# A change to a kernel

A Trainium2 kernel in raw Bass. Each change is traced through the code before it is run; then its result is given, and at the end why.

## The inputs

From the reference program:

~~~python
kernel_name = 'mk_decoder_postln_d1_seqx_r4_3c8a14'
~~~

The reference program's inputs, by name, type and shape:

~~~text
x: float32 [16, 128, 256]
ctx_1024: float32 [16, 128, 256]
L0_attn_wq: float32 [16, 256, 16]
L0_attn_bq: float32 [16, 1, 16]
L0_attn_wk: float32 [16, 256, 16]
L0_attn_bk: float32 [16, 1, 16]
L0_attn_wv: float32 [16, 256, 16]
L0_attn_bv: float32 [16, 1, 16]
L0_attn_wo: float32 [256, 256]
L0_attn_bo: float32 [256]
L0_xattn_w: float32 [256]
L0_xattn_u: float32 [256]
L0_ffn_Wg: float32 [8, 256]
L0_ffn_W1: float32 [8, 256, 1024]
L0_ffn_b1: float32 [8, 1024]
L0_ffn_W2: float32 [8, 1024, 256]
L0_ffn_b2: float32 [8, 256]
~~~

## The kernel

This version passes the check below. Parts that the changes do not touch are left out, as marked.

~~~python
from contextlib import ExitStack
import concourse.bass as bass
from concourse import mybir
F32 = mybir.dt.float32
F32R = mybir.dt.float32r
F16 = mybir.dt.float16
BF16 = mybir.dt.bfloat16
ALU = mybir.AluOpType
ACT = mybir.ActivationFunctionType
AX_X = mybir.AxisListType.X
P = 128
EPS = 1e-5
def decoder_layer(nc, x, ctx_in, wq, wk, wv, wo, cols, bv, bo, wg, w1, b1, w2, b2, out):
    B, S, D = x.shape
    E, _, F = w1.shape
    H = 16
    DH = D // H
    C = D // P
    HC = H // C
    HQ = HC // 2
    FC = F // P
    PAIR = 2
    BLK = 4
    NPAIR = B // PAIR
    NBLK = B // BLK
    TOK = BLK * S
    VW = DH + 1
    QUADS = PAIR * C * 2
    UNITS = PAIR * C
    SC = 4
    SLOTS = FC + BLK
    STEPS = SC * SLOTS
    RING = 4
    PIECES = 4
    PW = C * F // PIECES
    assert S == P and C == 2 and DH == 16 and TOK == 512 and E == 2 * SC
    with ExitStack() as ctx:
        def sb(name, shape, dt=F32):
            return ctx.enter_context(nc.sbuf_tensor(name, shape, dt))
        def sem(name):
            return ctx.enter_context(nc.semaphore(name))
        ident = sb("ident", [P, P])
        head_mask = sb("head_mask", [P, HC])
# ... lines 44 to 55 left out
        wg_hi = sb("wg_hi", [P, C, P], F32R)
        wg_lo = sb("wg_lo", [P, C, P], F32R)
        b1_all = sb("b1_all", [P, E * FC])
        b2_raw = sb("b2_raw", [E, D])
        b2_hi = sb("b2_hi", [E, D], F32R)
        b2_lo = sb("b2_lo", [E, D], F32R)
# ... lines 62 to 64 left out
        ctx_sb = sb("ctx_sb", [P, PAIR, D])
        x_bo = sb("x_bo", [P, PAIR, D])
        xt_hi = sb("xt_hi", [P, C, PAIR * S], F32R)
        xt_lo = sb("xt_lo", [P, C, PAIR * S], F32R)
# ... lines 69 to 79 stand in the diff
        v_lo = sb("v_lo", [P, PAIR, H, VW], BF16)
        neg_max = sb("neg_max", [P, QUADS, HQ])
        probs = sb("probs", [P, 2, 2, HQ, S])
        pt_hi = sb("pt_hi", [P, 2, HQ, S], F16)
# ... lines 84 to 89 left out
        spare = sb("spare", [P, 5])
        var_eps = sb("var_eps", [P, 3, BLK])
        rstd = sb("rstd", [P, 3, BLK])
        y1t = sb("y1t", [P, C, PAIR, S])
        ctx_t = sb("ctx_t", [P, C, PAIR, S])
        exp_k = sb("exp_k", [P, C, PAIR, S])
        exp_uk = sb("exp_uk", [P, C, PAIR, S])
        inc_a = sb("inc_a", [P, C, PAIR, S])
        inc_b = sb("inc_b", [P, C, PAIR, S])
        x2 = sb("x2", [P, BLK, D])
        x2t_hi = sb("x2t_hi", [P, C, TOK], F32R)
        x2t_lo = sb("x2t_lo", [P, C, TOK], F32R)
        logits = sb("logits", [P, BLK, E])
        route_exps = sb("route_exps", [P, BLK, E])
# ... lines 104 to 109 stand in the diff
        w1_hi = sb("w1_hi", [P, C * F], F32R)
        w1_lo = sb("w1_lo", [P, C * F], F32R)
        w2_hi = sb("w2_hi", [P, C * F], F32R)
        w2_lo = sb("w2_lo", [P, C * F], F32R)
# ... lines 114 to 116 left out
        acc = sb("acc", [P, BLK, D])
        w1h = w1_hi[:].rearrange("p (c f) -> p c f", c=C)
        w1l = w1_lo[:].rearrange("p (c f) -> p c f", c=C)
        w2h = w2_hi[:].rearrange("p (c d) -> p c d", c=FC)
        w2l = w2_lo[:].rearrange("p (c d) -> p c d", c=FC)
# ... lines 122 to 131 stand in the diff
        def by_chunk(t):
            return t[:].rearrange("p (c n) -> p c n", c=C)
        def by_head(t):
            return t[:].rearrange("p (h t) -> p h t", h=HQ)
        def by_tile(t):
            return t[:].rearrange("p (j d) -> p j d", j=PAIR)
# ... lines 138 to 158 left out
        k_rest_ready = sem("k_rest_ready")
        kd_ready = sem("kd_ready")
        v_step = sem("v_step")
        scores_ps = sem("scores_ps")
# ... lines 163 to 185 left out
        xa_step = sem("xa_step")
        mix_a_ready = sem("mix_a_ready")
        mix_ready = sem("mix_ready")
        x2_ps = sem("x2_ps")
        ln2_step = sem("ln2_step")
        ln2_eps = sem("ln2_eps")
        ln2_rstd = sem("ln2_rstd")
        x2_ready = sem("x2_ready")
        x2t_ps = sem("x2t_ps")
        x2t_hi_ready = sem("x2t_hi_ready")
        x2t_ready = sem("x2t_ready")
        logits_t_ps = sem("logits_t_ps")
        logits_t_ready = sem("logits_t_ready")
        logits_ps = sem("logits_ps")
# ... lines 200 to 210 stand in the diff
        out_ready = sem("out_ready")
        stored = sem("stored")
        w1_loaded = sem("w1_loaded")
        w2_loaded = sem("w2_loaded")
        w1_hi_ready = sem("w1_hi_ready")
        w1_ready = sem("w1_ready")
        w2_hi_ready = sem("w2_hi_ready")
        w2_ready = sem("w2_ready")
        up_done = sem("up_done")
        gelu_done = sem("gelu_done")
        h_hi_ready = sem("h_hi_ready")
        h_ready = sem("h_ready")
        down_done = sem("down_done")
        added = sem("added")
# ... lines 225 to 227 left out
        def _(sp):
            def load_pair(p):
                sp.wait_ge(y1_sum, p)
                sp.dma_start(x_in[:], x[bass.ds(PAIR * p, PAIR)].rearrange("j s d -> s j d")).then_inc(x_loaded, 16)
                sp.wait_ge(ctx_t_ps, p)
# ... lines 233 to 247 stand in the diff
                             w.rearrange("(c p) d -> p c d", p=P)).then_inc(proj_loaded, 16)
            sp.dma_start(bqk[:], cols[:, 0:2, :]).then_inc(consts_loaded, 16)
            sp.dma_start(wu[:], cols[:, 2:4, :]).then_inc(consts_loaded, 16)
            sp.dma_start(bv_all[:], bv.rearrange("(a d) -> a d", a=1).to_broadcast([P, D])).then_inc(consts_loaded, 16)
            sp.dma_start(bo_all[:], bo.rearrange("(a d) -> a d", a=1).to_broadcast([P, D])).then_inc(consts_loaded, 16)
            for c in range(C):
                sp.dma_start(wg_raw[:, c, :], wg[c]).then_inc(consts_loaded, 16)
            sp.dma_start(b1_all[:], b1).then_inc(consts_loaded, 16)
            sp.dma_start(b2_raw[:], b2).then_inc(consts_loaded, 16)
            sp.dma_start(ctx_sb[:], ctx_in[0:PAIR].rearrange("j s d -> s j d")).then_inc(ctx_loaded, 16)
            load_w1(0, 0)
# ... lines 259 to 277 stand in the diff
                nc.tensor.matmul(ps, hi, rhs_hi, start=first, stop=False)
                nc.tensor.matmul(ps, hi, rhs_lo, start=False, stop=False)
                return nc.tensor.matmul(ps, lo, rhs_hi, start=False, stop=last)
            def project(ps, which, c):
                for kc in range(C):
                    cols = slice(c * P, (c + 1) * P)
                    mm = product(ps, proj_hi[:, which, kc, cols], proj_lo[:, which, kc, cols],
                                 xt_hi[:, kc, :], xt_lo[:, kc, :], kc == 0, kc == C - 1)
                return mm
            def project_rows(ps, which, j):
                for kc in range(C):
                    rows = slice(j * S, (j + 1) * S)
# ... lines 290 to 292 left out
            def turn(dst, src):
                for c in range(C):
                    for j in range(PAIR):
                        mm = nc.tensor.transpose(dst[:, c, j * S:(j + 1) * S], src[:, j, c * P:(c + 1) * P], ident[:])
                return mm
            def scores(p, u):
# ... lines 299 to 301 left out
                rows = slice(j * S, (j + 1) * S)
                if u == 2:
                    pe.wait_ge(att_ready, UNITS * p + 2)
                for i in range(2):
                    if u % 2:
# ... lines 307 to 313 stand in the diff
                    pe.wait_ge(probs_ready, QUADS * p + (g + 1))
                    for h in range(HQ):
                        mm = nc.tensor.transpose(by_head(bank[2 + i])[:, h, :], probs[:, u % 2, i, h, :], ident[:])
                    mm.then_inc(pt_ps, 1)
# ... lines 318 to 336 left out
            def attend(p, s):
                if s == X_STEP:
                    pe.wait_ge(x_loaded, 16 * (p + 1))
                    turn(by_chunk(bank[0]), x_in).then_inc(xt_ps, 1)
                if s == QK_STEP:
                    pe.wait_ge(xt_ready, p + 1)
                    project(by_chunk(bank[1])[:, 0, :], 0, 0)
                    project(by_chunk(bank[1])[:, 1, :], 0, 1).then_inc(q_ps, 1)
                    project(by_chunk(bank[2])[:, 0, :], 1, 0)
                    project(by_chunk(bank[2])[:, 1, :], 1, 1).then_inc(k_ps, 1)
                if s == V_STEP:
                    project_rows(by_tile(bank[3])[:, 0, :], 2, 0)
                    project_rows(by_tile(bank[3])[:, 1, :], 2, 1).then_inc(v_ps, 1)
                if s == SCORE_STEP[0]:
                    pe.wait_ge(q_ready, p + 1)
                for u in range(UNITS):
                    if s == SCORE_STEP[u]:
                        scores(p, u)
                    if s == TURN_STEP[u]:
                        turn_probs(p, u)
                    if s == VALUE_STEP[u]:
                        weigh_values(p, u)
                if s == ATT_STEP:
                    pe.wait_ge(att_ready, UNITS * (p + 1))
                    turn(by_chunk(bank[2]), att).then_inc(att_t_ps, 1)
                if s == WO_STEP:
                    pe.wait_ge(att_t_ready, p + 1)
                    project_rows(by_tile(bank[3])[:, 0, :], 3, 0)
                    project_rows(by_tile(bank[3])[:, 1, :], 3, 1).then_inc(wo_ps, 1)
                if s == CTX_STEP:
                    pe.wait_ge(ctx_loaded, 16 * (p + 1))
                    turn(by_chunk(bank[1]), ctx_sb).then_inc(ctx_t_ps, 1)
                if s == Y1_STEP:
                    pe.wait_ge(y1_ready, p + 1)
                    turn(by_chunk(bank[0]), y1).then_inc(y1t_ps, 1)
                if s == BACK_STEP:
                    pe.wait_ge(mix_ready, p + 1)
                    for j in range(PAIR):
# ... lines 375 to 404 stand in the diff
                if c >= 2:
                    pe.wait_ge(gelu_done, FC * n + (c - 1))
                cols = slice(c * P, (c + 1) * P)
                for kc in range(C):
                    mm = product(up_ps[c % 2][:], w1h[:, kc, cols], w1l[:, kc, cols],
                                 x2t_hi[:, kc, :], x2t_lo[:, kc, :], kc == 0, kc == C - 1)
                mm.then_inc(up_done, 1)
            def down(n, t):
                if t == 0:
                    pe.wait_ge(w2_ready, PIECES * (n + 1))
                if t >= 2:
                    pe.wait_ge(added, BLK * n + (t - 1))
                rows = slice(t * S, (t + 1) * S)
                for c in range(FC):
                    if t == 0:
                        pe.wait_ge(h_ready, FC * n + (c + 1))
                    mm = product(down_ps[t % 2][:, 0:D], h_hi[:, c, rows], h_lo[:, c, rows],
                                 w2h[:, c, :], w2l[:, c, :], c == 0, c == FC - 1)
                mm.then_inc(down_done, 1)
# ... lines 424 to 445 stand in the diff
                for t in range(BLK):
                    down(e + (NBLK - 1) * E, t)
        @block.scalar
        def _(act):
            def split_hi(dst, src, i):
                cols = slice(i * PW, (i + 1) * PW)
                return nc.scalar.activation(dst[:, cols], src[:, cols], ACT.Copy)
            def attend(p, s):
                if s == X_STEP:
                    act.wait_ge(xt_ps, p + 1)
                    nc.scalar.activation(xt_hi[:], by_chunk(bank[0]), ACT.Copy).then_inc(xt_hi_ready, 1)
                if s == QK_STEP:
                    act.wait_ge(q_ps, p + 1)
                    for dst in (q_all, q_hi):
                        for c in range(C):
                            a = nc.scalar.activation(dst[:, c, :], by_chunk(bank[1])[:, c, :], ACT.Identity,
# ... lines 462 to 468 stand in the diff
                    a.then_inc(k_hi_ready, 1)
                for u in range(UNITS):
                    if s == EXP_STEP[u]:
                        for i in range(2):
                            act.wait_ge(shifted, QUADS * p + (2 * u + i + 1))
                            nc.scalar.activation(probs[:, u % 2, i], probs[:, u % 2, i], ACT.Exp).then_inc(probs_ready, 1)
# ... lines 475 to 487 left out
                if s == XEXP_STEP:
                    act.wait_ge(y1t_ps, p + 1)
                    k = by_cjt(bank[0])
                    nc.scalar.activation(y1t[:], k, ACT.Copy)
                    nc.scalar.activation(exp_k[:], k, ACT.Exp)
                    nc.scalar.activation(inc_b[:, :, :, 2:S], k[:, :, :, 1:S - 1], ACT.Exp, scale=-1.0)
# ... lines 494 to 509 stand in the diff
            def hidden(n, e, c):
                act.wait_ge(up_done, FC * n + (c + 1))
# ... lines 512 to 524 stand in the diff
                if i == 0:
                    act.wait_ge(w1_loaded, 16 * (n + 1))
                    if not isinstance(n, int):
                        act.wait_ge(up_done, FC * n)
                split_hi(w1_hi, w1_raw, i).then_inc(w1_hi_ready, 1)
# ... lines 530 to 535 left out
            nc.scalar.activation(wg_hi[:, :, 0:E], wg_raw[:], ACT.Copy).then_inc(act_setup, 1)
            act.wait_ge(proj_loaded, 16 * 4)
            for i in range(4):
                nc.scalar.activation(proj_hi[:, i], w2_raw[:].rearrange("p (i c d) -> p i c d", i=4, c=C)[:, i],
                                     ACT.Copy).then_inc(proj_hi_ready, 1)
# ... lines 541 to 562 stand in the diff
                    hidden(e + (NBLK - 1) * E, e, c)
                for i in range(PIECES):
                    split_w1(e + ((NBLK - 1) * E + 1), i)
            for c in range(FC):
                hidden(NBLK * E - 1, E - 1, c)
        @block.vector
        def _(dve):
            def low(dst, src, hi):
                return nc.vector.tensor_tensor(dst, src, hi.bitcast(F32), ALU.subtract)
            def norm(src, dst, which, tiles, step, eps_done, base, summed=None):
                for j in range(tiles):
                    i = nc.vector.bn_stats(stats[:, j, :], src[j])
                i.then_inc(step, 1)
                dve.wait_ge(step, 2 * base + 1)
                nc.vector.tensor_copy(spare[:, which:which + 1], stats[:, 0, 1:2])
                for j in range(tiles):
                    i = nc.vector.bn_aggr(moments[:, which, j, :], stats[:, j, :])
                i.then_inc(step, 1)
                dve.wait_ge(step, 2 * base + 2)
                dve.wait_ge(eps_done, base + 1)
                for j in range(tiles):
                    i = nc.vector.tensor_scalar(dst[j], src[j], moments[:, which, j, 0:1], rstd[:, which, j:j + 1],
                                                ALU.subtract, ALU.mult)
                return i
# ... lines 587 to 598 stand in the diff
                if s == QK_STEP:
# ... lines 600 to 615 stand in the diff
                    nc.vector.tensor_tensor(heads(v_all), heads(v_all), v_hi[:, :, :, 0:DH], ALU.subtract).then_inc(v_step, 1)
                    dve.wait_ge(v_step, 5 * p + 3)
                    nc.vector.tensor_copy(v_mid[:, :, :, 0:DH], heads(v_all)).then_inc(v_step, 1)
                    dve.wait_ge(v_step, 5 * p + 4)
                    nc.vector.tensor_tensor(v_lo[:, :, :, 0:DH], heads(v_all), v_mid[:, :, :, 0:DH], ALU.subtract).then_inc(v_step, 1)
# ... lines 621 to 662 left out
                if s == REC_STEP:
# ... lines 664 to 667 left out
                    dve.wait_ge(xa_step, 6 * p + 1)
                    for i, (state, inc) in enumerate(((scan_a, inc_a), (scan_b, inc_b))):
                        for c in range(C):
                            for j in range(PAIR):
                                o = nc.vector.tensor_tensor_scan(state[:, c, j, :], decay_row[:, i, c, :], inc[:, c, j, :],
                                                                 0.0, ALU.mult, ALU.add)
# ... lines 674 to 680 stand in the diff
                    dve.wait_ge(xa_step, 6 * p + 5)
# ... lines 682 to 728 stand in the diff
                    hidden_lo(n, c)
            def finish(b):
                dve.wait_ge(added, BLK * E * (b + 1))
                tiles = [acc[:, t] for t in range(BLK)]
                norm(tiles, tiles, 2, BLK, ln3_step, ln3_rstd, b).then_inc(out_ready, 1)
# ... lines 734 to 752 left out
            low(b2_lo[:], b2_raw[:], b2_hi[:]).then_inc(dve_setup, 1)
            for i in range(PIECES):
                dve.wait_ge(proj_hi_ready, i + 1)
                low(proj_lo[:, i], w2_raw[:].rearrange("p (i c d) -> p i c d", i=4, c=C)[:, i], proj_hi[:, i])\
# ... lines 757 to 786 stand in the diff
        @block.gpsimd
        def _(pool):
            def root(which, tiles, step, eps_done, rstd_done, base):
                pool.wait_ge(step, 2 * base + 2)
                nc.gpsimd.tensor_tensor(var_eps[:, which, 0:tiles], moments[:, which, 0:tiles, 1], eps_row[:, 0:tiles],
                                        ALU.add).then_inc(eps_done, 1)
# ... lines 793 to 795 left out
            def attend(p, s):
                if s == X_STEP:
                    pool.wait_ge(x_loaded, 16 * (p + 1))
                    for j in range(PAIR):
                        i = nc.gpsimd.tensor_tensor(x_bo[:, j], x_in[:, j], bo_all[:], ALU.add)
                    i.then_inc(x_bo_ready, 1)
                if s == WO_STEP:
                    root(0, PAIR, ln1_step, ln1_eps, ln1_rstd, p)
# ... lines 804 to 810 stand in the diff
                cols = slice(i * PW, (i + 1) * PW)
                return nc.gpsimd.tensor_tensor(dst[:, cols], src[:, cols], hi[:, cols].bitcast(F32), ALU.subtract)
            def split_w2(n, i):
                pool.wait_ge(w2_hi_ready, PIECES * n + (i + 1))
                low(w2_lo, w2_raw, w2_hi, i).then_inc(w2_ready, 1)
            def split_w1(n, i):
                pool.wait_ge(w1_hi_ready, PIECES * n + (i + 1))
                low(w1_lo, w1_raw, w1_hi, i).then_inc(w1_ready, 1)
# ... lines 819 to 827 left out
            nc.gpsimd.affine_select(out=head_mask[:], in_=head_mask[:], compare_op=ALU.is_ge, fill=0.0,
                                    base=0, pattern=[[-DH, HC]], channel_multiplier=1).then_inc(masks_made, 1)
            pool.wait_ge(masks_made, 5)
            nc.gpsimd.affine_select(out=head_mask[:], in_=head_mask[:], compare_op=ALU.is_ge, fill=0.0,
                                    base=DH - 1, pattern=[[DH, HC]], channel_multiplier=-1).then_inc(masks_made, 1)
# ... lines 833 to 851 stand in the diff
                    split_w2(e + (NBLK - 1) * E, i)
                for i in range(PIECES):
                    split_w1(e + ((NBLK - 1) * E + 1), i)
# ... lines 855 to 867 stand in the diff
    import numpy as _np
    import concourse.bacc as _bacc
    from concourse.bass_utils import run_bass_kernel_spmd as _run
    a = {k.replace("L0_", ""): _np.asarray(v) for k, v in inputs.items()}
    D = a["x"].shape[2]
    E, F = a["ffn_b1"].shape
# ... lines 874 to 892 left out
~~~

## The check

Each version is built for the chip and then run in the instruction-level simulator with its race detector on. The run must end, and the outputs must be finite and agree with the reference within bounds. A version can fail by a data race, a semaphore race, a deadlock, NaN or inf, wrong values, a read of memory that it has not written, or a refusal by the build. The simulator fills memory that was never written with NaN and refuses most reads of bytes that still belong to an earlier tile. The race detector takes semaphore waits and drains, with what follows from them, as order. Queue order serves between TensorE's matmuls and transposes, except in the row-tile case below; on another engine it does not order a compute instruction's write after an earlier compute instruction's read, whatever the distance. It also counts as data races, when nothing orders them, two engines on one PSUM bank and 32-partition quadrant, reads included; two matmuls from different row tiles of one tiling mode into one bank and quadrant; and two Pool instructions in which different Q7 cores both read or both write the same 16 partitions, the cores being counted from each operand's start partition. A wait on an engine's compute instruction covers its earlier compute instructions. Most reads of SBUF or PSUM bytes last written under another tensor's name are refused, padding included.

## Change 1, to the kernel above

~~~diff
--- before.py
+++ after.py
@@ -69,11 +69,9 @@
         q_all = sb("q_all", [P, C, PAIR * S])
         q_hi = sb("q_hi", [P, C, PAIR * S], F32R)
         q_lo = sb("q_lo", [P, C, PAIR * S], F32R)
-        k_all = sb("k_all", [P, C, PAIR * S])
+        k_both = sb("k_both", [P, 2, C, PAIR * S])
         k_hi = sb("k_hi", [P, C, PAIR * S], F32R)
-        k_rest = sb("k_rest", [P, C, PAIR * S])
-        kd_hi = sb("kd_hi", [P, PAIR, HC, S], F32R)
-        kd_lo = sb("kd_lo", [P, PAIR, HC, S], F32R)
+        kd = sb("kd", [P, 2, PAIR, HC, S], F32R)
         v_all = sb("v_all", [P, PAIR, D])
         v_hi = sb("v_hi", [P, PAIR, H, VW], BF16)
         v_mid = sb("v_mid", [P, PAIR, H, VW], BF16)
@@ -104,6 +102,7 @@
         route_max = sb("route_max", [P, BLK])
         route_sum = sb("route_sum", [P, BLK])
         route_inv = sb("route_inv", [P, BLK])
+        next_gate = sb("next_gate", [P, BLK, E])
         gate = sb("gate", [P, BLK, E])
         w1_raw = sb("w1_raw", [P, C * F])
         w2_raw = sb("w2_raw", [P, C * F])
@@ -122,10 +121,8 @@
         gt_hi = xt_hi[:].rearrange("p c n -> p (c n)")[0:E]
         gt_lo = xt_lo[:].rearrange("p c n -> p (c n)")[0:E]
         logits_t = exp_uk[:].rearrange("p c j t -> p (c j t)")
-        scan_a = exp_k
-        scan_b = k_rest[:].rearrange("p c (j t) -> p c j t", j=PAIR)
-        mix = q_all[:].rearrange("p c (j t) -> p c j t", j=PAIR)
-        mix_a = k_all[:].rearrange("p c (j t) -> p c j t", j=PAIR)
+        scan_a, scan_b = inc_a, inc_b
+        mix = exp_k[:]
         up_ps = [ctx.enter_context(nc.psum_tensor(f"up_ps{i}", [P, TOK], F32)) for i in range(2)]
         down_ps = [ctx.enter_context(nc.psum_tensor(f"down_ps{i}", [P, 512], F32)) for i in range(2)]
         bank = [ctx.enter_context(nc.psum_tensor(f"bank{i}", [P, 512], F32)) for i in range(4)]
@@ -200,11 +197,13 @@
         route_step = sem("route_step")
         route_exp = sem("route_exp")
         gate_ready = sem("gate_ready")
+        gates_taken = sem("gates_taken")
         gate_t_ps = sem("gate_t_ps")
         gate_hi_ready = sem("gate_hi_ready")
         gate_t_ready = sem("gate_t_ready")
         b2_ps = sem("b2_ps")
-        acc_ready = sem("acc_ready")
+        acc_free = sem("acc_free")
+        x2_biased = sem("x2_biased")
         ln3_step = sem("ln3_step")
         ln3_eps = sem("ln3_eps")
         ln3_rstd = sem("ln3_rstd")
@@ -233,15 +232,19 @@
                 sp.dma_start(ctx_sb[:], ctx_in[bass.ds(PAIR * p, PAIR)].rearrange("j s d -> s j d")).then_inc(ctx_loaded, 16)
             def load_w1(e, n):
                 sp.wait_ge(w1_ready, PIECES * n)
-                sp.dma_start(w1_raw[:].rearrange("p (c f) -> p c f", c=C),
-                             w1[bass.ds(e, 1)].rearrange("a (c p) f -> p (a c) f", p=P)).then_inc(w1_loaded, 16)
+                w = w1[e] if isinstance(e, int) else w1[bass.ds(e, 1)].rearrange("a r f -> (a r) f")
+                sp.dma_start(w1_raw[:].rearrange("p (c f) -> p c f", c=C), w.rearrange("(c p) f -> p c f", p=P))\
+                    .then_inc(w1_loaded, 16)
             def load_w2(e, n):
                 sp.wait_ge(w2_ready, PIECES * n)
-                sp.dma_start(w2_raw[:].rearrange("p (c d) -> p c d", c=FC),
-                             w2[bass.ds(e, 1)].rearrange("a (c p) d -> p (a c) d", p=P)).then_inc(w2_loaded, 16)
+                w = w2[e] if isinstance(e, int) else w2[bass.ds(e, 1)].rearrange("a r d -> (a r) d")
+                sp.dma_start(w2_raw[:].rearrange("p (c d) -> p c d", c=FC), w.rearrange("(c p) d -> p c d", p=P))\
+                    .then_inc(w2_loaded, 16)
             def store(b):
                 sp.wait_ge(out_ready, b + 1)
                 sp.dma_start(out[bass.ds(BLK * b, BLK)].rearrange("j s d -> s j d"), acc[:]).then_inc(stored, 16)
+                sp.wait_ge(stored, 16 * (b + 1))
+                sp.sem_inc(acc_free, 1)
             sp.dma_start(x_in[:], x[0:PAIR].rearrange("j s d -> s j d")).then_inc(x_loaded, 16)
             for i, w in enumerate((wq, wk, wv, wo)):
                 sp.dma_start(w2_raw[:].rearrange("p (i c d) -> p i c d", i=4, c=C)[:, i],
@@ -259,19 +262,18 @@
             sp.wait_ge(proj_ready, PIECES)
             load_w2(0, 0)
             load_pair(1)
+            sp.sem_inc(acc_free, 1)
             with sp.Fori(0, NBLK - 1) as b:
-                with sp.Fori(0, E // SC) as half:
-                    load_pair(2 * b + half + 2)
-                    for k in range(SC):
-                        after = half * SC + (k + 1) if k < SC - 1 else half * -SC + SC
-                        load_w1(after, b * E + half * SC + (k + 1))
-                        load_w2(after, b * E + half * SC + (k + 1))
+                for e in range(E):
+                    if e % SC == 0:
+                        load_pair(2 * b + (e // SC + 2))
+                    load_w1((e + 1) % E, b * E + (e + 1))
+                    load_w2((e + 1) % E, b * E + (e + 1))
                 store(b)
             with sp.Fori(0, E - 1) as e:
                 load_w1(e + 1, e + ((NBLK - 1) * E + 1))
                 load_w2(e + 1, e + ((NBLK - 1) * E + 1))
             store(NBLK - 1)
-            sp.wait_ge(stored, 16 * NBLK)
         @block.tensor
         def _(pe):
             def product(ps, hi, lo, rhs_hi, rhs_lo, first=True, last=True):
@@ -307,7 +309,7 @@
                         pe.wait_ge(shifted, QUADS * p + (2 * u - 1 + i))
                     heads = slice(i * HQ, (i + 1) * HQ)
                     product(by_head(bank[i]), q_hi[:, c, rows], q_lo[:, c, rows],
-                            kd_hi[:, j, heads, :], kd_lo[:, j, heads, :]).then_inc(scores_ps, 1)
+                            kd[:, 0, j, heads, :], kd[:, 1, j, heads, :]).then_inc(scores_ps, 1)
             def turn_probs(p, u):
                 for i in range(2):
                     g = 2 * u + i
@@ -375,30 +377,35 @@
                         for c in range(C):
                             mm = nc.tensor.transpose(by_tile(bank[2])[:, j, c * P:(c + 1) * P], mix[:, c, j, :], ident[:])
                     mm.then_inc(x2_ps, 1)
-            def route(b):
-                pe.wait_ge(x2_ready, 2 * (b + 1))
-                for c in range(C):
+            def route(b, part):
+                if part == 0:
+                    pe.wait_ge(x2_ready, 2 * (b + 1))
+                    for c in range(C):
+                        for t in range(BLK):
+                            mm = nc.tensor.transpose(bank[c][:, t * S:(t + 1) * S], x2[:, t, c * P:(c + 1) * P], ident[:])
+                        mm.then_inc(x2t_ps, 1)
+                if part == 1:
+                    pe.wait_ge(x2t_ready, C * (b + 1))
+                    for kc in range(C):
+                        mm = product(bank[2][:], wg_hi[:, kc, :], wg_lo[:, kc, :],
+                                     x2t_hi[:, kc, :], x2t_lo[:, kc, :], kc == 0, kc == C - 1)
+                    mm.then_inc(logits_t_ps, 1)
+                if part == 2:
+                    pe.wait_ge(logits_t_ready, b + 1)
                     for t in range(BLK):
-                        mm = nc.tensor.transpose(bank[c][:, t * S:(t + 1) * S], x2[:, t, c * P:(c + 1) * P], ident[:])
-                    mm.then_inc(x2t_ps, 1)
-                pe.wait_ge(x2t_ready, C * (b + 1))
-                for kc in range(C):
-                    mm = product(bank[2][:], wg_hi[:, kc, :], wg_lo[:, kc, :],
-                                 x2t_hi[:, kc, :], x2t_lo[:, kc, :], kc == 0, kc == C - 1)
-                mm.then_inc(logits_t_ps, 1)
-                pe.wait_ge(logits_t_ready, b + 1)
-                for t in range(BLK):
-                    mm = nc.tensor.transpose(bank[3][:, t * P:(t + 1) * P], logits_t[:, t * S:(t + 1) * S], ident[:])
-                mm.then_inc(logits_ps, 1)
-                pe.wait_ge(gate_ready, b + 1)
-                for t in range(BLK):
-                    mm = nc.tensor.transpose(bank[2][0:E, t * S:(t + 1) * S], gate[:, t, :], ident[:])
-                mm.then_inc(gate_t_ps, 1)
-                pe.wait_ge(gate_t_ready, b + 1)
-                for t in range(BLK):
-                    rows = slice(t * S, (t + 1) * S)
-                    mm = product(by_tile(bank[t // 2])[:, t % 2, :], gt_hi[:, rows], gt_lo[:, rows], b2_hi[:], b2_lo[:])
-                mm.then_inc(b2_ps, 1)
+                        mm = nc.tensor.transpose(bank[3][:, t * P:(t + 1) * P], logits_t[:, t * S:(t + 1) * S], ident[:])
+                    mm.then_inc(logits_ps, 1)
+                if part == 3:
+                    pe.wait_ge(gate_ready, b + 1)
+                    for t in range(BLK):
+                        mm = nc.tensor.transpose(bank[2][0:E, t * S:(t + 1) * S], next_gate[:, t, :], ident[:])
+                    mm.then_inc(gate_t_ps, 1)
+                if part == 4:
+                    pe.wait_ge(gate_t_ready, b + 1)
+                    for t in range(BLK):
+                        rows = slice(t * S, (t + 1) * S)
+                        mm = product(by_tile(bank[t // 2])[:, t % 2, :], gt_hi[:, rows], gt_lo[:, rows], b2_hi[:], b2_lo[:])
+                    mm.then_inc(b2_ps, 1)
             def up(n, c):
                 if c == 0:
                     pe.wait_ge(w1_ready, PIECES * (n + 1))
@@ -424,22 +431,25 @@
             pe.wait_ge(masks_made, MASKS)
             pe.wait_ge(proj_ready, PIECES)
             pe.wait_ge(dve_setup, DVE_SETUP)
-            with pe.Fori(0, 2) as p:
-                for s in range(STEPS):
-                    attend(p, s)
-            route(0)
+            for p, s in ALONE:
+                attend(p, s)
+            for part in range(ROUTE_PARTS):
+                route(0, part)
             with pe.Fori(0, NBLK - 1) as b:
-                with pe.Fori(0, E // SC) as half:
-                    for k in range(SC):
-                        for c in range(FC):
-                            up(b * E + half * SC + k, c)
-                            if k == 0 and c == 0:
-                                pe.wait_ge(acc_ready, b + 1)
-                            attend(2 * b + half + 2, k * SLOTS + c)
-                        for t in range(BLK):
-                            down(b * E + half * SC + k, t)
-                            attend(2 * b + half + 2, k * SLOTS + FC + t)
-                route(b + 1)
+                for e in range(E):
+                    half, k = divmod(e, SC)
+                    for c in range(FC):
+                        up(b * E + e, c)
+                        if (e, c) == (0, 0):
+                            pe.wait_ge(x2_biased, b + 1)
+                        attend(2 * b + (half + 2), k * SLOTS + c)
+                    if e == E - 1:
+                        route(b + 1, 0)
+                    for t in range(BLK):
+                        down(b * E + e, t)
+                        attend(2 * b + (half + 2), k * SLOTS + FC + t)
+                        if e == E - 1:
+                            route(b + 1, t + 1)
             with pe.Fori(0, E) as e:
                 for c in range(FC):
                     up(e + (NBLK - 1) * E, c)
@@ -462,7 +472,7 @@
                                                      bias=bq_scaled[:, c:c + 1], scale=DH ** -0.5)
                     a.then_inc(q_hi_ready, 1)
                     act.wait_ge(k_ps, p + 1)
-                    for dst in (k_all, k_hi):
+                    for dst in (k_both[:, 0], k_hi):
                         for c in range(C):
                             a = nc.scalar.activation(dst[:, c, :], by_chunk(bank[2])[:, c, :], ACT.Identity,
                                                      bias=bqk[:, 1, c:c + 1])
@@ -494,16 +504,20 @@
                     for c in range(C):
                         a = nc.scalar.activation(exp_uk[:, c], k[:, c], ACT.Exp, bias=wu[:, 1, c:c + 1])
                     a.then_inc(exps_ready, 1)
-            def route(b):
-                for c in range(C):
-                    act.wait_ge(x2t_ps, C * b + (c + 1))
-                    nc.scalar.activation(x2t_hi[:, c, :], bank[c][:], ACT.Copy).then_inc(x2t_hi_ready, 1)
-                act.wait_ge(logits_t_ps, b + 1)
-                nc.scalar.activation(logits_t, bank[2][:], ACT.Copy).then_inc(logits_t_ready, 1)
-                act.wait_ge(route_step, 4 * b + 2)
-                nc.scalar.activation(route_exps[:], logits[:], ACT.Exp).then_inc(route_exp, 1)
-                act.wait_ge(gate_t_ps, b + 1)
-                nc.scalar.activation(gt_hi, bank[2][0:E, :], ACT.Copy).then_inc(gate_hi_ready, 1)
+            def route(b, part):
+                if part == 0:
+                    for c in range(C):
+                        act.wait_ge(x2t_ps, C * b + (c + 1))
+                        nc.scalar.activation(x2t_hi[:, c, :], bank[c][:], ACT.Copy).then_inc(x2t_hi_ready, 1)
+                if part == 1:
+                    act.wait_ge(logits_t_ps, b + 1)
+                    nc.scalar.activation(logits_t, bank[2][:], ACT.Copy).then_inc(logits_t_ready, 1)
+                if part == 2:
+                    act.wait_ge(route_step, 4 * b + 2)
+                    nc.scalar.activation(route_exps[:], logits[:], ACT.Exp).then_inc(route_exp, 1)
+                if part == 3:
+                    act.wait_ge(gate_t_ps, b + 1)
+                    nc.scalar.activation(gt_hi, bank[2][0:E, :], ACT.Copy).then_inc(gate_hi_ready, 1)
             def hidden_hi(n, c):
                 act.wait_ge(gelu_done, FC * n + (c + 1))
                 nc.scalar.activation(h_hi[:, c, :], h_all[:, c % RING, :], ACT.Copy).then_inc(h_hi_ready, 1)
@@ -512,13 +526,9 @@
                 if c >= RING:
                     act.wait_ge(h_ready, FC * n + (c - RING + 1))
                 nc.scalar.activation(h_all[:, c % RING, :], up_ps[c % 2][:], ACT.Gelu_apprx_tanh,
-                                     bias=b1_all[:, bass.ds(e * FC + c, 1)]).then_inc(gelu_done, 1)
+                                     bias=b1_all[:, e * FC + c:e * FC + c + 1] if isinstance(e, int) else b1_all[:, bass.ds(e * FC + c, 1)]).then_inc(gelu_done, 1)
                 if c > 0:
                     hidden_hi(n, c - 1)
-                if c < PIECES:
-                    if c == 0:
-                        act.wait_ge(w2_loaded, 16 * (n + 1))
-                    split_hi(w2_hi, w2_raw, c).then_inc(w2_hi_ready, 1)
                 if c == FC - 1:
                     hidden_hi(n, c)
             def split_w1(n, i):
@@ -541,22 +551,23 @@
             for i in range(PIECES):
                 split_w1(0, i)
             act.wait_ge(act_setup, 3)
-            with act.Fori(0, 2) as p:
-                for s in range(STEPS):
-                    attend(p, s)
-            route(0)
-            nc.scalar.activation(spare[:, 4:5], spare[:, 3:4], ACT.Gelu_apprx_tanh)
+            for p, s in ALONE:
+                attend(p, s)
+            for part in range(ROUTE_PARTS):
+                route(0, part)
             with act.Fori(0, NBLK - 1) as b:
-                with act.Fori(0, E // SC) as half:
-                    for k in range(SC):
-                        n = b * E + half * SC + k
-                        for c in range(FC):
-                            hidden(n, half * SC + k, c)
-                            attend(2 * b + half + 2, k * SLOTS + c)
-                        for t in range(BLK):
-                            split_w1(b * E + half * SC + (k + 1), t)
-                            attend(2 * b + half + 2, k * SLOTS + FC + t)
-                route(b + 1)
+                for e in range(E):
+                    half, k = divmod(e, SC)
+                    for c in range(FC):
+                        hidden(b * E + e, e, c)
+                        attend(2 * b + (half + 2), k * SLOTS + c)
+                    if e == E - 1:
+                        route(b + 1, 0)
+                    for t in range(BLK):
+                        split_w1(b * E + (e + 1), t)
+                        attend(2 * b + (half + 2), k * SLOTS + FC + t)
+                        if e == E - 1:
+                            route(b + 1, t + 1)
             nc.scalar.activation(spare[:, 4:5], spare[:, 3:4], ACT.Gelu_apprx_tanh)
             with act.Fori(0, E - 1) as e:
                 for c in range(FC):
@@ -587,12 +598,13 @@
             def diagonal(p, c):
                 if c > 0:
                     dve.wait_ge(scores_ps, QUADS * p + 2 * PAIR * c)
-                for dst, src in ((kd_hi, k_all), (kd_lo, k_rest)):
-                    for h in range(HC):
-                        i = nc.vector.tensor_scalar(dst[:, :, h, :], src[:, c, :].rearrange("p (j t) -> p j t", j=PAIR),
-                                                    head_mask[:, h:h + 1], None, ALU.mult)
+                for h in range(HC):
+                    i = nc.vector.tensor_scalar(kd[:, :, :, h, :], k_both[:, :, c, :].rearrange("p a (j t) -> p a j t", j=PAIR),
+                                                head_mask[:, h:h + 1], None, ALU.mult)
                 i.then_inc(kd_ready, 1)
-            def attend(p, s):
+            def heads(t):
+                return t[:].rearrange("p j (h e) -> p j h e", h=H)
+            def attend(p, half, s):
                 if s == X_STEP:
                     dve.wait_ge(xt_hi_ready, p + 1)
                     low(xt_lo[:], by_chunk(bank[0]), xt_hi[:]).then_inc(xt_ready, 1)
@@ -600,16 +612,15 @@
                     dve.wait_ge(q_hi_ready, p + 1)
                     low(q_lo[:], q_all[:], q_hi[:]).then_inc(q_ready, 1)
                     dve.wait_ge(k_hi_ready, p + 1)
-                    low(k_rest[:], k_all[:], k_hi[:]).then_inc(k_rest_ready, 1)
+                    low(k_both[:, 1], k_both[:, 0], k_hi[:]).then_inc(k_rest_ready, 1)
                     dve.wait_ge(k_rest_ready, p + 1)
                     diagonal(p, 0)
                 if s == V_STEP:
-                    def heads(t):
-                        return t[:].rearrange("p j (h e) -> p j h e", h=H)
                     dve.wait_ge(v_ps, p + 1)
                     for j in range(PAIR):
                         i = nc.vector.tensor_tensor(v_all[:, j], by_tile(bank[3])[:, j], bv_all[:], ALU.add)
                     i.then_inc(v_step, 1)
+                if s == VSPLIT_STEP:
                     dve.wait_ge(v_step, 5 * p + 1)
                     nc.vector.tensor_copy(v_hi[:, :, :, 0:DH], heads(v_all)).then_inc(v_step, 1)
                     dve.wait_ge(v_step, 5 * p + 2)
@@ -674,7 +685,7 @@
                         o.then_inc(xa_step, 1)
                     flat = mix.rearrange("p c j t -> p (c j) t")
                     dve.wait_ge(xa_step, 6 * p + 3)
-                    nc.vector.tensor_tensor(mix, ctx_t[:], scan_b, ALU.mult).then_inc(xa_step, 1)
+                    nc.vector.tensor_tensor(mix, ctx_t[:], scan_b[:], ALU.mult).then_inc(xa_step, 1)
                     dve.wait_ge(xa_step, 6 * p + 4)
                     nc.vector.tensor_tensor(flat, flat, ramp[:].rearrange("p (a t) -> p a t", a=1).to_broadcast([P, C * PAIR, S]),
                                             ALU.add).then_inc(xa_step, 1)
@@ -682,47 +693,57 @@
                     nc.vector.tensor_tensor(mix, mix, exp_uk[:], ALU.mult).then_inc(xa_step, 1)
                     dve.wait_ge(xa_step, 6 * p + 6)
                     dve.wait_ge(mix_a_ready, p + 1)
-                    nc.vector.tensor_tensor(mix, mix, mix_a, ALU.add).then_inc(mix_ready, 1)
+                    nc.vector.tensor_tensor(mix, mix, y1t[:], ALU.add).then_inc(mix_ready, 1)
                 if s == BACK_STEP:
                     dve.wait_ge(x2_ps, p + 1)
-                    norm([by_tile(bank[2])[:, j] for j in range(PAIR)], x2_tiles(p), 1, PAIR, ln2_step, ln2_rstd, p)\
+                    norm([by_tile(bank[2])[:, j] for j in range(PAIR)], [x2[:, PAIR * half + j] for j in range(PAIR)], 1, PAIR, ln2_step, ln2_rstd, p)\
                         .then_inc(x2_ready, 1)
-            half_of = {}
-            def x2_tiles(p):
-                return [x2[:, bass.ds(PAIR * half_of["pair"] + j, 1), :].rearrange("p a d -> p (a d)") for j in range(PAIR)]
-            def route(b):
-                for c in range(C):
-                    dve.wait_ge(x2t_hi_ready, C * b + (c + 1))
-                    low(x2t_lo[:, c, :], bank[c][:], x2t_hi[:, c, :]).then_inc(x2t_ready, 1)
-                dve.wait_ge(logits_ps, b + 1)
-                lg = bank[3][:].rearrange("p (t e) -> p t e", t=BLK)[:, :, 0:E]
-                def over_experts(v):
-                    return v[:].rearrange("p (t a) -> p t a", a=1).to_broadcast([P, BLK, E])
-                nc.vector.tensor_reduce(route_max[:], lg, AX_X, ALU.max, negate=True).then_inc(route_step, 1)
-                dve.wait_ge(route_step, 4 * b + 1)
-                nc.vector.tensor_tensor(logits[:], lg, over_experts(route_max), ALU.add).then_inc(route_step, 1)
-                dve.wait_ge(route_exp, b + 1)
-                nc.vector.tensor_reduce(route_sum[:], route_exps[:], AX_X, ALU.add).then_inc(route_step, 1)
-                dve.wait_ge(route_step, 4 * b + 3)
-                nc.vector.reciprocal(route_inv[:], route_sum[:]).then_inc(route_step, 1)
-                dve.wait_ge(route_step, 4 * b + 4)
-                nc.vector.tensor_tensor(gate[:], route_exps[:], over_experts(route_inv), ALU.mult).then_inc(gate_ready, 1)
-                dve.wait_ge(gate_hi_ready, b + 1)
-                low(gt_lo, bank[2][0:E, :], gt_hi).then_inc(gate_t_ready, 1)
-                dve.wait_ge(b2_ps, b + 1)
-                dve.wait_ge(stored, 16 * b)
-                for i in range(2):
-                    o = nc.vector.tensor_tensor(acc[:, 2 * i:2 * i + 2, :], by_tile(bank[i]), x2[:, 2 * i:2 * i + 2, :], ALU.add)
-                o.then_inc(acc_ready, 1)
+            def over_experts(v):
+                return v[:].rearrange("p (t a) -> p t a", a=1).to_broadcast([P, BLK, E])
+            def route(b, part):
+                if part == 0:
+                    for c in range(C):
+                        dve.wait_ge(x2t_hi_ready, C * b + (c + 1))
+                        low(x2t_lo[:, c, :], bank[c][:], x2t_hi[:, c, :]).then_inc(x2t_ready, 1)
+                if part == 2:
+                    dve.wait_ge(logits_ps, b + 1)
+                    lg = bank[3][:].rearrange("p (t e) -> p t e", t=BLK)[:, :, 0:E]
+                    nc.vector.tensor_reduce(route_max[:], lg, AX_X, ALU.max, negate=True).then_inc(route_step, 1)
+                    dve.wait_ge(route_step, 4 * b + 1)
+                    nc.vector.tensor_tensor(logits[:], lg, over_experts(route_max), ALU.add).then_inc(route_step, 1)
+                    dve.wait_ge(route_exp, b + 1)
+                    nc.vector.tensor_reduce(route_sum[:], route_exps[:], AX_X, ALU.add).then_inc(route_step, 1)
+                    dve.wait_ge(route_step, 4 * b + 3)
+                    nc.vector.reciprocal(route_inv[:], route_sum[:]).then_inc(route_step, 1)
+                if part == 3:
+                    dve.wait_ge(route_step, 4 * b + 4)
+                    nc.vector.tensor_tensor(next_gate[:], route_exps[:], over_experts(route_inv), ALU.mult).then_inc(gate_ready, 1)
+                    dve.wait_ge(gate_hi_ready, b + 1)
+                    low(gt_lo, bank[2][0:E, :], gt_hi).then_inc(gate_t_ready, 1)
+                if part == 4:
+                    dve.wait_ge(b2_ps, b + 1)
+                    for i in range(2):
+                        pair = x2[:, 2 * i:2 * i + 2, :]
+                        o = nc.vector.tensor_tensor(pair, by_tile(bank[i]), pair, ALU.add)
+                    o.then_inc(x2_biased, 1)
+            def take_gates(b):
+                dve.wait_ge(gate_ready, b + 1)
+                nc.vector.tensor_copy(gate[:], next_gate[:]).then_inc(gates_taken, 1)
             def hidden_lo(n, c):
                 dve.wait_ge(h_hi_ready, FC * n + (c + 1))
                 low(h_lo[:, c, :], h_all[:, c % RING, :], h_hi[:, c, :]).then_inc(h_ready, 1)
-            def add_expert(n, e, t):
+            def add_expert(n, e, t, first=False):
                 dve.wait_ge(down_done, BLK * n + (t + 1))
-                nc.vector.scalar_tensor_tensor(out=acc[:, t, :], in0=down_ps[t % 2][:, 0:D],
-                                               scalar=gate[:, t, bass.ds(e, 1)], in1=acc[:, t, :],
+                weight = gate[:, t, e:e + 1] if isinstance(e, int) else gate[:, t, bass.ds(e, 1)]
+                nc.vector.scalar_tensor_tensor(out=acc[:, t, :], in0=down_ps[t % 2][:, 0:D], scalar=weight,
+                                               in1=x2[:, t, :] if first else acc[:, t, :],
                                                op0=ALU.mult, op1=ALU.add).then_inc(added, 1)
             def expert_up(n, c):
+                if c < PIECES:
+                    if c == 0:
+                        dve.wait_ge(w2_loaded, 16 * (n + 1))
+                    cols = slice(c * PW, (c + 1) * PW)
+                    nc.vector.tensor_copy(w2_hi[:, cols], w2_raw[:, cols]).then_inc(w2_hi_ready, 1)
                 if c > 0:
                     hidden_lo(n, c - 1)
                 if c == FC - 1:
@@ -757,30 +778,40 @@
                     .then_inc(proj_ready, 1)
             dve.wait_ge(masks_made, MASKS)
             dve.wait_ge(dve_setup, DVE_SETUP)
-            with dve.Fori(0, 2) as p:
-                half_of["pair"] = p
-                for s in range(STEPS):
-                    attend(p, s)
-            route(0)
+            for p, s in ALONE:
+                attend(p, p, s)
+            for part in range(ROUTE_PARTS):
+                route(0, part)
+            take_gates(0)
             with dve.Fori(0, NBLK - 1) as b:
-                with dve.Fori(0, E // SC) as half:
-                    half_of["pair"] = half
-                    for k in range(SC):
-                        n = b * E + half * SC + k
-                        for c in range(FC):
-                            expert_up(n, c)
-                            attend(2 * b + half + 2, k * SLOTS + c)
-                        for t in range(BLK):
-                            if k == 0 and t == 0:
-                                dve.wait_ge(acc_ready, b + 1)
-                            add_expert(n, half * SC + k, t)
-                            attend(2 * b + half + 2, k * SLOTS + FC + t)
+                dve.wait_ge(x2_biased, b + 1)
+                dve.wait_ge(gates_taken, b + 1)
+                for e in range(E):
+                    half, k = divmod(e, SC)
+                    for c in range(FC):
+                        expert_up(b * E + e, c)
+                        attend(2 * b + (half + 2), half, k * SLOTS + c)
+                    if e == 0:
+                        dve.wait_ge(acc_free, b + 1)
+                    if e == E - 1:
+                        route(b + 1, 0)
+                    for t in range(BLK):
+                        add_expert(b * E + e, e, t, e == 0)
+                        attend(2 * b + (half + 2), half, k * SLOTS + FC + t)
+                        if e == E - 1:
+                            route(b + 1, t + 1)
                 finish(b)
-                route(b + 1)
-            with dve.Fori(0, E) as e:
+                take_gates(b + 1)
+            for c in range(FC):
+                expert_up((NBLK - 1) * E, c)
+            dve.wait_ge(x2_biased, NBLK)
+            dve.wait_ge(gates_taken, NBLK)
+            dve.wait_ge(acc_free, NBLK)
+            for t in range(BLK):
+                add_expert((NBLK - 1) * E, 0, t, True)
+            with dve.Fori(1, E) as e:
                 for c in range(FC):
                     expert_up(e + (NBLK - 1) * E, c)
-                dve.wait_ge(acc_ready, NBLK)
                 for t in range(BLK):
                     add_expert(e + (NBLK - 1) * E, e, t)
             finish(NBLK - 1)
@@ -804,7 +835,7 @@
                 if s == REC_STEP:
                     pool.wait_ge(xa_step, 6 * p + 2)
                     pool.wait_ge(exps_ready, p + 1)
-                    nc.gpsimd.tensor_tensor(mix_a, y1t[:], scan_a[:], ALU.add).then_inc(mix_a_ready, 1)
+                    nc.gpsimd.tensor_tensor(y1t[:], y1t[:], scan_a[:], ALU.add).then_inc(mix_a_ready, 1)
                 if s == BACK_STEP:
                     root(1, PAIR, ln2_step, ln2_eps, ln2_rstd, p)
             def low(dst, src, hi, i):
@@ -833,19 +864,18 @@
             pool.wait_ge(consts_loaded, 16 * CONSTS)
             for i in range(PIECES):
                 split_w1(0, i)
-            with pool.Fori(0, 2) as p:
-                for s in range(STEPS):
-                    attend(p, s)
+            for p, s in ALONE:
+                attend(p, s)
             with pool.Fori(0, NBLK - 1) as b:
-                with pool.Fori(0, E // SC) as half:
-                    for k in range(SC):
-                        for c in range(FC):
-                            if c < PIECES:
-                                split_w2(b * E + half * SC + k, c)
-                            attend(2 * b + half + 2, k * SLOTS + c)
-                        for t in range(BLK):
-                            split_w1(b * E + half * SC + (k + 1), t)
-                            attend(2 * b + half + 2, k * SLOTS + FC + t)
+                for e in range(E):
+                    half, k = divmod(e, SC)
+                    for c in range(FC):
+                        if c < PIECES:
+                            split_w2(b * E + e, c)
+                        attend(2 * b + (half + 2), k * SLOTS + c)
+                    for t in range(BLK):
+                        split_w1(b * E + (e + 1), t)
+                        attend(2 * b + (half + 2), k * SLOTS + FC + t)
                 finish(b)
             with pool.Fori(0, E - 1) as e:
                 for i in range(PIECES):
@@ -855,13 +885,16 @@
             for i in range(PIECES):
                 split_w2(NBLK * E - 1, i)
             finish(NBLK - 1)
-X_STEP, QK_STEP, V_STEP = 0, 1, 2
-SCORE_STEP = [6, 7, 16, 17]
+X_STEP, QK_STEP, V_STEP, VSPLIT_STEP = 0, 2, 3, 8
+SCORE_STEP = [6, 7, 18, 19]
 EXP_STEP = [8, 9, 20, 21]
 TURN_STEP = [10, 12, 22, 24]
-VALUE_STEP = [11, 13, 23, 25]
-ATT_STEP, WO_STEP, CTX_STEP, Y1_STEP = 27, 28, 29, 30
-XEXP_STEP, REC_STEP, BACK_STEP = 32, 33, 37
+VALUE_STEP = [11, 14, 23, 26]
+ATT_STEP, CTX_STEP, WO_STEP, Y1_STEP = 28, 29, 30, 33
+XEXP_STEP, REC_STEP, BACK_STEP = 33, 34, 40
+LAST_STEP = BACK_STEP
+ALONE = [(0, s) for s in range(LAST_STEP + 1)] + [(1, s) for s in range(LAST_STEP + 1)]
+ROUTE_PARTS = 5
 MASKS = 6
 DVE_SETUP = 4
 def kernel(**inputs):
~~~

### Trace

Step 1. The hunks in order.
- k_all and k_rest become k_both; kd_hi and kd_lo become kd.
- next_gate is new.
- scan_a/scan_b become inc_a/inc_b, and mix becomes exp_k. The old mix_a alias is dropped.
- Semaphores: gates_taken, acc_free and x2_biased come in, acc_ready goes.
- SP: integer expert loads; store waits on stored, then increments acc_free; the e loop is unrolled.
- PE: kd slices; route in 5 parts, placed between down calls; ALONE unrolled.
- ACT: k_both; route parts; the w2_hi split and one dummy Gelu are removed; integer e in the bias slice.
- DVE: one diagonal op per head; V split moved to VSPLIT_STEP; y1t is the last addend; x2 biased in place; take_gates; w2_hi copies; first expert adds onto x2.
- Pool: mix_a is written into y1t.
- Step constants change.

Step 2. Sizes. The proj view of w2_raw holds 4·C·D = 2048 columns; D = 256. With b1_all [P, E*FC] and C*F matching w2_raw, FC = 8 fits, giving SLOTS 12 and STEPS 48. BACK_STEP 40 is slot k=3, c=4. At k=3 the t slots are steps 44 to 47, with no attention. k_both is 4 KiB, the same as k_all plus k_rest; kd equals the old pair; next_gate adds 128 bytes.

Step 3. Is the merged diagonal legal and right? Output kd[:, :, :, h, :] is [P,2,2,128] with three free steps, and the input k_both[:, :, c, :] splits into a, j, t likewise. Plane 0 is k rounded to F32R and masked, plane 1 the rest, as before. `low(k_both[:, 1], k_both[:, 0], k_hi[:])` is followed by the k_rest_ready wait. The next pair's overwrite follows k_hi_ready, which follows k_ps, behind all earlier score matmuls.

Step 4. In-place scans. State and inc have identical patterns, so each element is read where it is written. ACT writes only columns 2:S of inc_b; who writes columns 0 and 1 is left out. If they are zero constants, the scan leaves them zero. DVE waits xa_step 6p+1 before and 6p+3 after. Pool reads inc_a after 6p+2. For pair p+1, ACT writes inc_b after y1t_ps p+2, which follows y1_ready from DVE, later than DVE's mix ops; DVE also waited `mix_a_ready, p + 1`, covering Pool's read.

Step 5. Does mix in exp_k destroy something live? Old scan_a already overwrote exp_k at that place. The first mix write follows 6p+3, and every later mix op has a wait (4, 5, 6). PE reads mix after mix_ready; ACT rewrites exp_k after the later y1t_ps. y1t: DVE's use in the left-out lines, if any, precedes 6p+1, and Pool waits 6p+2 before overwriting. DVE reads y1t after mix_ready's guard `dve.wait_ge(mix_a_ready, p + 1)`.

Step 6. w2_hi moves from ACT to DVE. Removed with it: the w2_loaded wait on ACT, and the cover by up_done. Is PE still reading w2_hi for expert n-1? DVE reaches expert_up(n, 0) after add_expert(n-1, 3), which waited down_done 4n, so all downs finished. PE had waited w2_ready, so Pool's reads are over too. `dve.wait_ge(w2_loaded, 16 * (n + 1))` guards the raw data. SP's load_w2(n+1) waits w2_ready 4(n+1), made in trip n. The last block covers n = 8(NBLK-1), then e = 1..7: every n once.

Step 7. Loads. Trip b, e=7 loads expert 0 with n = 8b+8; its w1_ready count comes from splits made in e=6, its w2_ready count from e=7's c slots. Then store(b) waits out_ready. DVE's finish needs no later SP load, since ACT's last split_w1 uses the load just issued. Pairs: 2b+2 at e=0, 2b+3 at e=4; the latter waits y1_sum and ctx_t_ps of pair 2b+2, steps about 30 of the first half.

Step 8. acc_free. The initial increment gives 1, met by b=0; store(0) gives 2 for b=1; the last block waits NBLK after NBLK-1 stores. Can a later increment meet an earlier wait? store(b) waits out_ready b+1, which follows DVE's wait in block b. The output DMA is landed (full 16) before the increment, so rewriting acc is ordered.

Step 9. Routing during e=7. PE order: ups, part 0, down 0, part 1, down 1, part 2, down 2, part 3, down 3, part 4. DVE: part 0, add 0, add 1, part 2, add 2, part 3, add 3, part 4. Down 2 needs add 0; logits_ps needs down 1 and ACT part 1, which sits after split_w1 t=0. Route_step 4b+2 feeds ACT part 2, whose exp feeds DVE. Part 3: gate_ready, transpose, gt_hi on ACT, gt_lo on DVE. No cycle appears. The 4b+4 wait survives at the head of part 3.

Step 10. Are x2t_hi and the banks free then? ACT's x2t_ps wait stands behind all e=7 ups in PE's queue. Banks 0 and 1 were drained by ACT before mix and x2; bank 2 is read by norm before x2_ready; bank 3 holds the wo result read before y1. Part 4 reuses banks 0/1 after the x2t_lo reads. PE's next X_STEP waits `x2_biased, b + 1`, after DVE's reads. gt_hi aliases the same tensor xt_hi; its next write follows xt_ps, hence the b2 matmuls. logits_t in exp_uk is written after logits_t_ps, which depends on a DVE op past its exp_uk read.

Step 11. x2 and gates. x2 of block b is read by adds in e=0 only; the next BACK writes come at e=3 and e=7, behind norm waits on later DVE work. Part 4's in-place write follows PE's x2 transposes through b2_ps. The loop head waits x2_biased and gates_taken b+1. The gate copy follows finish(b)'s `added` wait, so e=7 adds used the old gates. next_gate is rewritten only after gates_taken. Final counts are both NBLK.

Step 12. Step constants. VSPLIT 8 lies before VALUE 11; DVE's bank 3 read stays at step 3, before turns at 10. The place of PE's v_step wait is left out. Value u=1 at 14 precedes score u=2 at 18, whose att_ready wait counts 2. Y1 and XEXP share 33: ACT waits only on PE, which waits y1_ready from step 30 work. REC 34 follows on DVE and Pool. BACK 40 precedes route at 44. No circular order shows.

Step 13. Weighing. The riskiest new accesses are the in-place x2 bias and the reuse of exp_k and inc_a; x2 is closed by `dve.wait_ge(b2_ps, b + 1)` plus the x2_biased waits, inc_a by mix_a_ready, and exp_k by the xa_step waits and the later y1t_ps. The residual doubt is columns 0 and 1 of inc_a/inc_b and the hidden v_step wait. The forecast is a pass.

Verdict before the run: it passes the check (chance of passing: 79 in 100).

### Result

The version passed the check.

## Why change 1 passed

A near version failed with a data race:

~~~text
RaceCondition: Single-core race (core 0)
WRITE(gate) without proper synchronization with prior op READ(gate) which is DVE instruction #512, but this WRITE is only synchronized with DVE instructions through #511.
[cut]
~~~

From that version to this one:

~~~diff
--- before.py
+++ after.py
@@ -801,6 +801,6 @@
                         if e == E - 1:
                             route(b + 1, t + 1)
+                finish(b)
                 take_gates(b + 1)
-                finish(b)
             for c in range(FC):
                 expert_up((NBLK - 1) * E, c)
~~~

The easiest break is the refill of `gate`. `take_gates(b + 1)` overwrites it while the adds of e = 7 have just read it, and by the stated check, queue order on the Vector engine does not order a write after an earlier read.

The printed order keeps it right. `finish(b)` first runs `dve.wait_ge(added, BLK * E * (b + 1))`, a count that only the last `add_expert` of the block completes.

The near version called `take_gates(b + 1)` before `finish(b)`. Its own wait on `gate_ready` covers only work up to the `next_gate` multiply in part 3. Part 4's `b2_ps` wait reaches further: PE waited `gate_t_ready`, so the `gt_lo` subtraction is covered as well. The add at t = 3 stands just after that subtraction, and no wait covers it.

That fits the message: synchronized through #511, likely the `gt_lo` subtraction, with the read #512 likely that add. The message names `gate` and both numbers, not the source lines. Splitting `next_gate` from `gate` keeps the early part 3 write off the gates still in use. Whether the near order would harm a run on a chip was not run.

The trace in hindsight. Step 11 decided it: "The gate copy follows finish(b)'s `added` wait". Recounted, that wait is for 4·8·(b+1) = 32(b+1) adds, all of the block, and the near version's race confirms that this order is needed.

Step 12 is false in "DVE's bank 3 read stays at step 3": `V_STEP` moves from 2 to 3. Its conclusion, before the turns at 10, holds.

Step 13 ranked the x2 bias and the reuse of `exp_k` and `inc_a` as riskiest and did not list the gate copy, which step 11 had closed.

Steps 4 and 12 left open columns 0 and 1 of `inc_a`/`inc_b` and PE's `v_step` wait. Those lines are left out; the pass settles both for the simulator.

To carry over. When a Vector copy refills a buffer that earlier Vector instructions read, look for a wait whose count includes the last reader, and check that the copy stands after that wait rather than after one that only covers the producer.
